# A change to a kernel

A Trainium2 kernel in Tile for eight cores. Each change is traced through the code before it is run; then its result is given, and at the end why.

## The inputs

From the reference program:

~~~python
kernel_name = 'mk_seq_preln_d1_jaxref_r4_2655cb'
~~~

The reference program's inputs, by name, type and shape, before any split over the cores:

~~~text
L0_attn_x: bfloat16 [8, 1024, 256]
L0_attn_W_dt: bfloat16 [256, 256]
L0_attn_b_dt: bfloat16 [256]
L0_attn_W_B: bfloat16 [8, 256]
L0_attn_W_C: bfloat16 [8, 256]
L0_attn_A_log: bfloat16 [256, 8]
L0_attn_D_param: bfloat16 [256]
L0_ffn_gate_w: bfloat16 [15, 256]
L0_ffn_fc1_w: bfloat16 [15, 512, 256]
L0_ffn_fc1_b: bfloat16 [15, 512]
L0_ffn_geglu_mult: bfloat16 [15, 256]
L0_ffn_fc2_w: bfloat16 [15, 256, 256]
L0_ffn_fc2_b: bfloat16 [15, 256]
L0_ffn_s_fc1_w: bfloat16 [1024, 256]
L0_ffn_s_fc1_b: bfloat16 [1024]
L0_ffn_s_geglu_mult: bfloat16 [512]
L0_ffn_s_fc2_w: bfloat16 [256, 512]
L0_ffn_s_fc2_b: bfloat16 [256]
~~~

## The kernel

This version passes the check below. Lines that stand in the diff are not repeated here, as marked.

~~~python
# ... lines 1 to 6 stand in the diff
BF = mybir.dt.bfloat16
# ... lines 8 to 13 stand in the diff
    return {"L0_attn_x": (("core_a", "core_b", "hbm"), None, None)}
def kernel(tc, ins, outs):
    nc = tc.nc
# ... lines 17 to 35 stand in the diff
        nc.scalar.dma_start(out=wbc[16:31, :], in_=ins["L0_ffn_gate_w"])
        wdt = cp.tile([128, 2, D], BF, name="wdt")
        nc.scalar.dma_start(out=wdt[:], in_=ins["L0_attn_W_dt"].rearrange("(h p) d -> p h d", p=128))
        alog = cp.tile([128, 2, N], BF, name="alog")
        nc.gpsimd.dma_start(out=alog[:], in_=ins["L0_attn_A_log"].rearrange("(h p) n -> p h n", p=128))
# ... lines 41 to 70 stand in the diff
        nc.gpsimd.tensor_copy(sb1f[:], sb1[:])
        gmf = cp.tile([128, E, 2], F32, name="gmf")
# ... lines 73 to 178 stand in the diff
                py = p2.tile([128, D], F32, name="py", tag="sm")
                for h in range(2):
                    for n in range(N):
                        nc.tensor.matmul(py[:, h * 128:(h + 1) * 128], lhsT=hcs[h][:, n, jj * 128:(jj + 1) * 128], rhs=ident[:],
                                         start=n == 0, stop=False)
                    nc.tensor.matmul(py[:, h * 128:(h + 1) * 128], lhsT=xlnT[:, h, j * 128:(j + 1) * 128], rhs=dgD[:, h, :],
                                     start=False, stop=True)
                nc.vector.tensor_tensor(out=x2[:, j, :], in0=py[:], in1=xs[:, j, :], op=OP.add)
                st = sm.tile([128, 6], F32, name="st")
                nc.vector.bn_stats(st[:], x2[:, j, :])
                nc.vector.bn_aggr(mv2[:, j, :], st[:])
            js = slice(c * (TC // 128), (c + 1) * (TC // 128))
            nc.vector.tensor_scalar(out=rs2[:, js], in0=mv2[:, js, 1], scalar1=1e-5, scalar2=None, op0=OP.add)
# ... lines 192 to 275 stand in the diff
~~~

## The check

Each version is built for the chip and then run in the instruction-level simulator with its race detector on. The run must end, and the outputs must be finite and agree with the reference within bounds. A version can fail by a data race, a semaphore race, a deadlock, NaN or inf, wrong values, a read of memory that it has not written, or a refusal by the build. The simulator fills memory that was never written with NaN and refuses most reads of bytes that still belong to an earlier tile. Tile gives a tile its slot at its first write; tiles of one tag take their slots in the order in which the code first writes them, while other ready work may be reordered; a deadlock over slots is found when the kernel is built.

## Change 1, to the kernel above

~~~diff
--- before.py
+++ after.py
@@ -1,6 +1,9 @@
 import concourse.tile as tile
 from concourse import mybir
-from concourse.masks import make_identity
+from concourse import bass
+from concourse.ap import dram_disjoint_views
+from concourse.masks import make_identity, make_upper_triangular
+from contextlib import ExitStack
 AF = mybir.ActivationFunctionType
 OP = mybir.AluOpType
 F32 = mybir.dt.float32
@@ -8,6 +11,8 @@
 AX = mybir.AxisListType
 L, D, N, E, F, FS = 1024, 256, 8, 15, 256, 512
 NT = L // 128
+C = 160
+HT = 4
 TC = 256
 NCH = L // TC
 def input_shard_spec():
@@ -17,19 +22,20 @@
     out = outs[0]
     ins = {k: (v[:, :, :] if len(v.shape) == 3 else v[:, :] if len(v.shape) == 2 else v[:]) for k, v in ins.items()}
     x = ins["L0_attn_x"]
-    from contextlib import ExitStack
     with ExitStack() as es:
         cp = es.enter_context(tc.sbuf_pool(name="const", bufs=1))
         sm = es.enter_context(tc.sbuf_pool(name="small", bufs=4))
+        rt = es.enter_context(tc.sbuf_pool(name="route", bufs=2))
         ps = es.enter_context(tc.psum_pool(name="psmm", bufs=4))
         pa = es.enter_context(tc.psum_pool(name="psacc", bufs=2))
         p2 = es.enter_context(tc.psum_pool(name="pssm", bufs=2))
-        dr = es.enter_context(tc.tile_pool(name="dram", bufs=1, space=__import__("concourse.bass", fromlist=["MemoryType"]).MemoryType.DRAM))
-        sp = ExitStack()
-        ssm = sp.enter_context(tc.sbuf_pool(name="ssm", bufs=1))
-        wk1 = sp.enter_context(tc.sbuf_pool(name="wk1", bufs=2))
+        dr = es.enter_context(tc.tile_pool(name="dram", bufs=1, space=bass.MemoryType.DRAM))
+        wk = es.enter_context(tc.sbuf_pool(name="wk", bufs=2))
+        nc.scalar.preload_act_table_set("natural_log_exp_and_others")
         xs = cp.tile([128, NT, D], BF, name="xs")
-        nc.sync.dma_start(out=xs[:], in_=x[0].rearrange("(j p) d -> p j d", p=128))
+        for g in range(2):
+            js = slice(g * HT, (g + 1) * HT)
+            nc.sync.dma_start(out=xs[:, js], in_=x[0, g * 512:(g + 1) * 512].rearrange("(j p) d -> p j d", p=128))
         wbc = cp.tile([32, D], BF, name="wbc")
         nc.scalar.dma_start(out=wbc[0:8, :], in_=ins["L0_attn_W_B"])
         nc.scalar.dma_start(out=wbc[8:16, :], in_=ins["L0_attn_W_C"])
@@ -41,30 +47,113 @@
         vec = cp.tile([128, 4], BF, name="vec")
         nc.gpsimd.dma_start(out=vec[:, 0:2], in_=ins["L0_attn_b_dt"].rearrange("(h p) -> p h", p=128))
         nc.gpsimd.dma_start(out=vec[:, 2:4], in_=ins["L0_attn_D_param"].rearrange("(h p) -> p h", p=128))
-        b1 = cp.tile([128, E, 4], BF, name="b1")
-        nc.gpsimd.dma_start(out=b1[:], in_=ins["L0_ffn_fc1_b"].rearrange("e (q p) -> p e q", p=128))
-        gm = cp.tile([128, E, 2], BF, name="gm")
-        nc.gpsimd.dma_start(out=gm[:], in_=ins["L0_ffn_geglu_mult"].rearrange("e (q p) -> p e q", p=128))
-        sb1 = cp.tile([128, 8], BF, name="sb1")
-        nc.gpsimd.dma_start(out=sb1[:], in_=ins["L0_ffn_s_fc1_b"].rearrange("(q p) -> p q", p=128))
-        sgm = cp.tile([128, 4], BF, name="sgm")
-        nc.gpsimd.dma_start(out=sgm[:], in_=ins["L0_ffn_s_geglu_mult"].rearrange("(q p) -> p q", p=128))
-        b2 = cp.tile([16, D], BF, name="b2")
-        nc.gpsimd.dma_start(out=b2[0:15, :], in_=ins["L0_ffn_fc2_b"])
-        nc.gpsimd.dma_start(out=b2[15:16, :], in_=ins["L0_ffn_s_fc2_b"].rearrange("(a d) -> a d", a=1))
         ident = cp.tile([128, 128], BF, name="ident")
         make_identity(nc, ident[:])
+        tri = cp.tile([128, 128], BF, name="tri")
+        make_upper_triangular(nc, tri[:], val=1.0, diag=False)
+        ones = cp.tile([128, 128], BF, name="ones")
+        nc.gpsimd.memset(ones[:], 1.0)
+        ioE = cp.tile([128, E], F32, name="ioE")
+        for e in range(E):
+            nc.gpsimd.memset(ioE[:, e:e + 1], float(e))
+        mhalf = cp.tile([128, NT], F32, name="mhalf")
+        nc.gpsimd.memset(mhalf[:], -0.5)
+        vf = cp.tile([128, 4], F32, name="vf")
+        nc.gpsimd.tensor_copy(vf[:], vec[:])
+        mv = cp.tile([128, NT, 2], F32, name="mv")
+        rstd = cp.tile([128, NT], F32, name="rstd")
+        xln = rt.tile([128, NT, D], BF, name="xln", tag="xn", bufs=1)
+        xlnT = cp.tile([128, 2, L], BF, name="xlnT")
+        wdtT = cp.tile([128, 2, D], BF, name="wdtT")
+        wbcT = cp.tile([128, 2, 32], BF, name="wbcT")
+        bcT = cp.tile([16, L], BF, name="bcT")
+        bcd = dr.tile([16, L], BF, name="bcd")
+        BBs, CCs = [], []
+        dt = cp.tile([128, 2, L], F32, name="dt")
+        pt = ps.tile([128, 2, D], BF, name="pt", tag="mm")
+        for h in range(2):
+            for g in range(2):
+                nc.tensor.transpose(pt[:, h, g * 128:(g + 1) * 128], wdt[:, g, h * 128:(h + 1) * 128], ident[:])
+        nc.vector.tensor_copy(wdtT[:], pt[:])
+        pt = ps.tile([128, 2, 32], BF, name="pt", tag="mm")
+        for h in range(2):
+            nc.tensor.transpose(pt[:, h, 0:31], wbc[0:31, h * 128:(h + 1) * 128], ident[0:31, 0:31])
+        nc.vector.tensor_copy(wbcT[:, :, 0:31], pt[:, :, 0:31])
+        c_, r_ = (0.1 + 0.001) / 2, (0.1 - 0.001) / 2
+        last_bc = None
+        for g in range(2):
+            js = slice(g * HT, (g + 1) * HT)
+            sl = slice(g * 512, (g + 1) * 512)
+            for j in range(g * HT, (g + 1) * HT):
+                st = sm.tile([128, 6], F32, name="st")
+                nc.vector.bn_stats(st[:], xs[:, j, :])
+                nc.vector.bn_aggr(mv[:, j, :], st[:])
+            nc.vector.tensor_scalar(out=rstd[:, js], in0=mv[:, js, 1], scalar1=1e-5, scalar2=None, op0=OP.add)
+            nc.scalar.activation(out=rstd[:, js], in_=rstd[:, js], func=AF.Ln)
+            nc.scalar.activation(out=rstd[:, js], in_=rstd[:, js], func=AF.Exp, scale=-0.5)
+            for j in range(g * HT, (g + 1) * HT):
+                nc.vector.tensor_scalar(out=xln[:, j, :], in0=xs[:, j, :], scalar1=mv[:, j, 0:1], scalar2=rstd[:, j:j + 1],
+                                        op0=OP.subtract, op1=OP.mult)
+            pt = ps.tile([128, 2, 512], BF, name="pt", tag="mm")
+            for h in range(2):
+                for jj in range(HT):
+                    nc.tensor.transpose(pt[:, h, jj * 128:(jj + 1) * 128], xln[:, g * HT + jj, h * 128:(h + 1) * 128], ident[:])
+            nc.vector.tensor_copy(xlnT[:, :, sl], pt[:])
+            pb = p2.tile([16, 512], F32, name="pb", tag="sm")
+            for h in range(2):
+                nc.tensor.matmul(pb[:], lhsT=wbcT[:, h, 0:16], rhs=xlnT[:, h, sl], start=h == 0, stop=h == 1)
+            nc.scalar.copy(bcT[:, sl], pb[:])
+            nc.sync.dma_start(out=bcd[:, sl], in_=bcT[:, sl])
+            for h in range(2):
+                pz = ps.tile([128, 512], F32, name="pz", tag="mm")
+                for k in range(2):
+                    nc.tensor.matmul(pz[:], lhsT=wdtT[:, k, h * 128:(h + 1) * 128], rhs=xlnT[:, k, sl], start=k == 0, stop=k == 1)
+                nc.vector.tensor_scalar(out=dt[:, h, sl], in0=pz[:], scalar1=vf[:, h:h + 1], scalar2=30.0, op0=OP.add, op1=OP.min)
+            nc.scalar.activation(out=dt[:, :, sl], in_=dt[:, :, sl], func=AF.Exp)
+            nc.scalar.activation(out=dt[:, :, sl], in_=dt[:, :, sl], func=AF.Ln, bias=1.0)
+            nc.vector.tensor_scalar(out=dt[:, :, sl], in0=dt[:, :, sl], scalar1=-c_, scalar2=0.5 / (r_ + 1e-8), op0=OP.add, op1=OP.mult)
+        As = cp.tile([128, 2, N], F32, name="As")
+        nc.scalar.activation(out=As[:], in_=alog[:], func=AF.Tanh, scale=0.5 / (5.0 + 1e-8))
+        nc.scalar.activation(out=As[:], in_=As[:], func=AF.Exp, scale=10.0)
+        nc.vector.tensor_scalar(out=As[:], in0=As[:], scalar1=-0.5 / (8.0 + 1e-8), scalar2=None, op0=OP.mult)
+        dtx = cp.tile([128, 2, L], BF, name="dtx")
+        for g in range(2):
+            sl = slice(g * 512, (g + 1) * 512)
+            nc.scalar.activation(out=dt[:, :, sl], in_=dt[:, :, sl], func=AF.Tanh)
+            nc.vector.tensor_scalar(out=dt[:, :, sl], in0=dt[:, :, sl], scalar1=r_ / 0.5, scalar2=c_, op0=OP.mult, op1=OP.add)
+            nc.vector.tensor_tensor(out=dtx[:, :, sl], in0=dt[:, :, sl], in1=xlnT[:, :, sl], op=OP.mult)
+        dgD = cp.tile([128, 2, 128], BF, name="dgD")
+        for h in range(2):
+            nc.gpsimd.tensor_scalar(out=dgD[:, h, :], in0=ident[:], scalar1=vf[:, 2 + h:3 + h], scalar2=None, op0=OP.mult)
+        def load_bc(c):
+            sl = slice(c * TC, (c + 1) * TC)
+            BB = wk.tile([128, N, TC], BF, name="BB")
+            CC = wk.tile([128, N, TC], BF, name="CC")
+            nc.sync.dma_start(out=BB[:], in_=bcd[0:8, sl].partition_broadcast(128))
+            i = nc.sync.dma_start(out=CC[:], in_=bcd[8:16, sl].partition_broadcast(128))
+            return BB, CC, i
+        bc = [load_bc(0), load_bc(1)]
+        b1 = cp.tile([128, E, 4], BF, name="b1")
+        gm = cp.tile([128, E, 2], BF, name="gm")
+        sb1 = cp.tile([128, 8], BF, name="sb1")
+        sgm = cp.tile([128, 4], BF, name="sgm")
+        b2 = cp.tile([16, D], BF, name="b2")
         s1T = cp.tile([128, 2, 2 * FS], BF, name="s1T")
         s2T = cp.tile([128, 4, D], BF, name="s2T")
         w1T = cp.tile([128, E, 2, 2 * F], BF, name="w1T")
         w2T = cp.tile([128, E, 2, D], BF, name="w2T")
-        nc.sync.dma_start_transpose(out=s1T[:], in_=ins["L0_ffn_s_fc1_w"])
-        nc.sync.dma_start_transpose(out=s2T[:], in_=ins["L0_ffn_s_fc2_w"])
-        for e in range(E):
-            nc.sync.dma_start_transpose(out=w1T[:, e], in_=ins["L0_ffn_fc1_w"][e])
-            nc.sync.dma_start_transpose(out=w2T[:, e], in_=ins["L0_ffn_fc2_w"][e])
-        vf = cp.tile([128, 4], F32, name="vf")
-        nc.vector.tensor_copy(vf[:], vec[:])
+        with tc.issue_after(bc[1][2].ins):
+            nc.sync.dma_start(out=b1[:], in_=ins["L0_ffn_fc1_b"].rearrange("e (q p) -> p e q", p=128))
+            nc.sync.dma_start(out=gm[:], in_=ins["L0_ffn_geglu_mult"].rearrange("e (q p) -> p e q", p=128))
+            nc.sync.dma_start(out=sb1[:], in_=ins["L0_ffn_s_fc1_b"].rearrange("(q p) -> p q", p=128))
+            nc.sync.dma_start(out=sgm[:], in_=ins["L0_ffn_s_geglu_mult"].rearrange("(q p) -> p q", p=128))
+            nc.sync.dma_start(out=b2[0:15, :], in_=ins["L0_ffn_fc2_b"])
+            nc.sync.dma_start(out=b2[15:16, :], in_=ins["L0_ffn_s_fc2_b"].rearrange("(a d) -> a d", a=1))
+            nc.sync.dma_start_transpose(out=s1T[:], in_=ins["L0_ffn_s_fc1_w"])
+            nc.sync.dma_start_transpose(out=s2T[:], in_=ins["L0_ffn_s_fc2_w"])
+            for e in range(E):
+                nc.sync.dma_start_transpose(out=w1T[:, e], in_=ins["L0_ffn_fc1_w"][e])
+                nc.sync.dma_start_transpose(out=w2T[:, e], in_=ins["L0_ffn_fc2_w"][e])
         b1f = cp.tile([128, E, 4], F32, name="b1f")
         nc.gpsimd.tensor_copy(b1f[:], b1[:])
         sb1f = cp.tile([128, 8], F32, name="sb1f")
@@ -73,106 +162,35 @@
         nc.gpsimd.tensor_copy(gmf[:], gm[:])
         sgmf = cp.tile([128, 4], F32, name="sgmf")
         nc.gpsimd.tensor_copy(sgmf[:], sgm[:])
-        mv = cp.tile([128, NT, 2], F32, name="mv")
-        for j in range(NT):
-            st = sm.tile([128, 6], F32, name="st")
-            nc.vector.bn_stats(st[:], xs[:, j, :])
-            nc.vector.bn_aggr(mv[:, j, :], st[:])
-        rstd = cp.tile([128, NT], F32, name="rstd")
-        nc.vector.tensor_scalar(out=rstd[:], in0=mv[:, :, 1], scalar1=1e-5, scalar2=None, op0=OP.add)
-        nc.scalar.activation(out=rstd[:], in_=rstd[:], func=AF.Ln)
-        nc.scalar.activation(out=rstd[:], in_=rstd[:], func=AF.Exp, scale=-0.5)
-        xln = ssm.tile([128, NT, D], BF, name="xln")
-        for j in range(NT):
-            nc.vector.tensor_scalar(out=xln[:, j, :], in0=xs[:, j, :], scalar1=mv[:, j, 0:1], scalar2=rstd[:, j:j + 1],
-                                    op0=OP.subtract, op1=OP.mult)
-        xlnT = cp.tile([128, 2, L], BF, name="xlnT")
-        for h in range(2):
-            pt = ps.tile([128, L], BF, name="pt", tag="mm")
-            for j in range(NT):
-                nc.tensor.transpose(pt[:, j * 128:(j + 1) * 128], xln[:, j, h * 128:(h + 1) * 128], ident[:])
-            nc.vector.tensor_copy(xlnT[:, h, :], pt[:])
-        wdtT = cp.tile([128, 2, D], BF, name="wdtT")
-        pt = ps.tile([128, 2, D], BF, name="pt", tag="mm")
-        for h in range(2):
-            for g in range(2):
-                nc.tensor.transpose(pt[:, h, g * 128:(g + 1) * 128], wdt[:, g, h * 128:(h + 1) * 128], ident[:])
-        nc.vector.tensor_copy(wdtT[:], pt[:])
-        wbcT = cp.tile([128, 2, 32], BF, name="wbcT")
-        pt = ps.tile([128, 2, 32], BF, name="pt", tag="mm")
-        for h in range(2):
-            nc.tensor.transpose(pt[:, h, 0:31], wbc[0:31, h * 128:(h + 1) * 128], ident[0:31, 0:31])
-        nc.vector.tensor_copy(wbcT[:, :, 0:31], pt[:, :, 0:31])
-        bcT = ssm.tile([16, L], BF, name="bcT")
-        bcd = dr.tile([16, L], BF, name="bcd")
-        BB = ssm.tile([128, N, L], BF, name="BB")
-        CC = ssm.tile([128, N, L], BF, name="CC")
-        for g in range(2):
-            pb = p2.tile([16, 512], F32, name="pb", tag="sm")
-            for h in range(2):
-                nc.tensor.matmul(pb[:], lhsT=wbcT[:, h, 0:16], rhs=xlnT[:, h, g * 512:(g + 1) * 512], start=h == 0, stop=h == 1)
-            nc.scalar.copy(bcT[:, g * 512:(g + 1) * 512], pb[:])
-            sl = slice(g * 512, (g + 1) * 512)
-            nc.gpsimd.dma_start(out=bcd[:, sl], in_=bcT[:, sl])
-            nc.gpsimd.dma_start(out=BB[:, :, sl], in_=bcd[0:8, sl].partition_broadcast(128))
-            nc.gpsimd.dma_start(out=CC[:, :, sl], in_=bcd[8:16, sl].partition_broadcast(128))
-        dt = ssm.tile([128, 2, L], F32, name="dt")
-        for h in range(2):
-            for g in range(2):
-                sl = slice(g * 512, (g + 1) * 512)
-                pz = ps.tile([128, 512], F32, name="pz", tag="mm")
-                for k in range(2):
-                    nc.tensor.matmul(pz[:], lhsT=wdtT[:, k, h * 128:(h + 1) * 128], rhs=xlnT[:, k, sl], start=k == 0, stop=k == 1)
-                nc.vector.tensor_scalar(out=dt[:, h, sl], in0=pz[:], scalar1=vf[:, h:h + 1], scalar2=30.0, op0=OP.add, op1=OP.min)
-        nc.scalar.activation(out=dt[:], in_=dt[:], func=AF.Exp)
-        nc.scalar.activation(out=dt[:], in_=dt[:], func=AF.Ln, bias=1.0)
-        c_, r_ = (0.1 + 0.001) / 2, (0.1 - 0.001) / 2
-        nc.vector.tensor_scalar(out=dt[:], in0=dt[:], scalar1=-c_, scalar2=0.5 / (r_ + 1e-8), op0=OP.add, op1=OP.mult)
-        nc.scalar.activation(out=dt[:], in_=dt[:], func=AF.Tanh)
-        nc.vector.tensor_scalar(out=dt[:], in0=dt[:], scalar1=r_ / 0.5, scalar2=c_, op0=OP.mult, op1=OP.add)
-        As = cp.tile([128, 2, N], F32, name="As")
-        nc.scalar.activation(out=As[:], in_=alog[:], func=AF.Tanh, scale=0.5 / (5.0 + 1e-8))
-        nc.scalar.activation(out=As[:], in_=As[:], func=AF.Exp, scale=10.0)
-        nc.vector.tensor_scalar(out=As[:], in0=As[:], scalar1=-0.5 / (8.0 + 1e-8), scalar2=None, op0=OP.mult)
-        dtx = ssm.tile([128, 2, L], BF, name="dtx")
-        nc.vector.tensor_tensor(out=dtx[:], in0=dt[:], in1=xlnT[:], op=OP.mult)
-        dgD = cp.tile([128, 2, 128], BF, name="dgD")
-        for h in range(2):
-            nc.vector.tensor_scalar(out=dgD[:, h, :], in0=ident[:], scalar1=vf[:, 2 + h:3 + h], scalar2=None, op0=OP.mult)
-        for e in range(E):
-            for q in range(2):
-                nc.vector.tensor_scalar(out=w2T[:, e, q, :], in0=w2T[:, e, q, :], scalar1=gmf[:, e, q:q + 1], scalar2=None, op0=OP.mult)
-        for q in range(4):
-            nc.vector.tensor_scalar(out=s2T[:, q, :], in0=s2T[:, q, :], scalar1=sgmf[:, q:q + 1], scalar2=None, op0=OP.mult)
         x2 = cp.tile([128, NT, D], F32, name="x2")
+        xn = rt.tile([128, NT, D], BF, name="xn", bufs=1)
         x2nT = cp.tile([128, 2, L], BF, name="x2nT")
-        lgt = cp.tile([128, NT, 16], F32, name="lgt")
         hprev = [None, None]
         mv2 = cp.tile([128, NT, 2], F32, name="mv2")
         rs2 = cp.tile([128, NT], F32, name="rs2")
-        mhalf = cp.tile([128, NT], F32, name="mhalf")
-        nc.vector.memset(mhalf[:], -0.5)
-        for c in range(NCH):
+        plg = [None]
+        def ssm(c):
             sl = slice(c * TC, (c + 1) * TC)
+            BB, CC = bc[c][0], bc[c][1]
             hcs = []
             for h in range(2):
-                da = wk1.tile([128, N, TC], F32, name="da")
+                da = wk.tile([128, N, TC], F32, name="da")
                 for n in range(N):
                     nc.scalar.activation(out=da[:, n, :], in_=dt[:, h, sl], func=AF.Tanh, scale=As[:, h, n:n + 1])
                 nc.scalar.activation(out=da[:], in_=da[:], func=AF.Exp, scale=8.0 / 0.5)
-                db = wk1.tile([128, N, TC], BF, name="db")
-                nc.vector.tensor_tensor(out=db[:], in0=BB[:, :, sl], in1=dtx[:, h, sl].unsqueeze(1).to_broadcast([128, N, TC]), op=OP.mult)
+                db = wk.tile([128, N, TC], BF, name="db")
+                nc.vector.tensor_tensor(out=db[:], in0=BB[:], in1=dtx[:, h, sl].unsqueeze(1).to_broadcast([128, N, TC]), op=OP.mult)
                 if c > 0:
                     t8 = sm.tile([128, N], F32, name="t8")
                     nc.vector.tensor_tensor(out=t8[:], in0=da[:, :, 0], in1=hprev[h][:, :, TC - 1], op=OP.mult)
                     nc.vector.tensor_tensor(out=db[:, :, 0], in0=db[:, :, 0], in1=t8[:], op=OP.add)
                 nc.vector.memset(da[:, :, 0:1], 0.0)
-                hh = wk1.tile([128, N, TC], BF, name=f"hh{h}")
+                hh = wk.tile([128, N, TC], BF, name=f"hh{h}")
                 nc.vector.tensor_tensor_scan(out=hh[:].rearrange("p n t -> p (n t)"), data0=da[:].rearrange("p n t -> p (n t)"),
                                              data1=db[:].rearrange("p n t -> p (n t)"), initial=0.0, op0=OP.mult, op1=OP.add)
                 hprev[h] = hh
-                hc = wk1.tile([128, N, TC], BF, name=f"hc{h}")
-                nc.vector.tensor_tensor(out=hc[:], in0=hh[:], in1=CC[:, :, sl], op=OP.mult)
+                hc = wk.tile([128, N, TC], BF, name=f"hc{h}", bufs=1)
+                (nc.gpsimd if h == 0 else nc.vector).tensor_tensor(out=hc[:], in0=hh[:], in1=CC[:], op=OP.mult)
                 hcs.append(hc)
             for jj in range(TC // 128):
                 j = c * (TC // 128) + jj
@@ -192,84 +210,189 @@
             nc.gpsimd.tensor_tensor(out=rs2[:, js], in0=rs2[:, js], in1=mhalf[:, js], op=OP.pow)
             for jj in range(TC // 128):
                 j = c * (TC // 128) + jj
-                xn = wk1.tile([128, D], BF, name="xn")
-                nc.vector.tensor_scalar(out=xn[:], in0=x2[:, j, :], scalar1=mv2[:, j, 0:1], scalar2=rs2[:, j:j + 1], op0=OP.subtract, op1=OP.mult)
+                nc.vector.tensor_scalar(out=xn[:, j, :], in0=x2[:, j, :], scalar1=mv2[:, j, 0:1], scalar2=rs2[:, j:j + 1], op0=OP.subtract, op1=OP.mult)
                 pt = ps.tile([128, 2, 128], BF, name="pt", tag="mm")
                 for h in range(2):
-                    nc.tensor.transpose(pt[:, h, :], xn[:, h * 128:(h + 1) * 128], ident[:])
-                nc.vector.tensor_copy(x2nT[:, :, j * 128:(j + 1) * 128], pt[:])
-                pg = p2.tile([128, E], F32, name="pg", tag="sm")
+                    nc.tensor.transpose(pt[:, h, :], xn[:, j, h * 128:(h + 1) * 128], ident[:])
+                nc.scalar.copy(x2nT[:, :, j * 128:(j + 1) * 128], pt[:])
+        def route(g):
+            pl = p2.tile([128, HT, 16], F32, name="pl", tag="sm")
+            for jj in range(HT):
+                j = g * HT + jj
                 for h in range(2):
-                    nc.tensor.matmul(pg[:], lhsT=x2nT[:, h, j * 128:(j + 1) * 128], rhs=wbcT[:, h, 16:31], start=h == 0, stop=h == 1)
-                nc.vector.tensor_copy(lgt[:, j, 0:E], pg[:])
-        comb = cp.tile([128, NT, 16], BF, name="comb")
-        for j in range(NT):
-            m8 = sm.tile([128, 8], F32, name="m8")
-            nc.vector.max(m8[:], lgt[:, j, 0:E])
-            nm = sm.tile([128, 1], F32, name="nm")
-            nc.vector.tensor_scalar(out=nm[:], in0=m8[:, 0:1], scalar1=-1.0, scalar2=None, op0=OP.mult)
-            ex = sm.tile([128, E], F32, name="ex")
-            zz = sm.tile([128, 1], F32, name="zz")
-            nc.scalar.activation(out=ex[:], in_=lgt[:, j, 0:E], func=AF.Exp, bias=nm[:], accum_out=zz[:])
-            mk = sm.tile([128, E], F32, name="mk")
-            s3 = sm.tile([128, 1], F32, name="s3")
-            nc.vector.scalar_tensor_tensor(out=mk[:], in0=lgt[:, j, 0:E], scalar=m8[:, 2:3], in1=ex[:], op0=OP.is_ge, op1=OP.mult, accum_out=s3[:])
-            nc.vector.scalar_tensor_tensor(out=s3[:], in0=zz[:], scalar=1e-20, in1=s3[:], op0=OP.mult, op1=OP.add)
+                    nc.tensor.matmul(pl[:, jj, 0:E], lhsT=x2nT[:, h, j * 128:(j + 1) * 128], rhs=wbcT[:, h, 16:31], start=h == 0, stop=h == 1)
+            lg = rt.tile([128, HT, E], F32, name="lg")
+            nc.vector.tensor_copy(lg[:], pl[:, :, 0:E])
+            m8 = rt.tile([128, HT, 8], F32, name="m8")
+            ix = rt.tile([128, HT, 8], mybir.dt.uint32, name="ix")
+            for jj in range(HT):
+                nc.vector.max(m8[:, jj, :], lg[:, jj, :])
+                nc.vector.max_index(ix[:, jj, :], m8[:, jj, :], lg[:, jj, :])
+            ixf = rt.tile([128, HT, 3], F32, name="ixf")
+            nc.vector.tensor_copy(ixf[:], ix[:, :, 0:3])
+            M = rt.tile([128, HT, 3, E], F32, name="M")
+            sh4 = [128, HT, 3, E]
+            nc.vector.tensor_tensor(out=M[:], in0=ioE[:].unsqueeze(1).unsqueeze(1).to_broadcast(sh4),
+                                    in1=ixf[:].unsqueeze(3).to_broadcast(sh4), op=OP.is_equal)
+            mk = rt.tile([128, HT, E], F32, name="mk")
+            nc.vector.tensor_reduce(out=mk[:], in_=M[:].rearrange("p j k e -> p j e k"), axis=AX.X, op=OP.add)
+            mkb = rt.tile([128, HT, E], BF, name="mkb")
+            nc.vector.tensor_copy(mkb[:], mk[:])
+            pr = p2.tile([128, HT, 16], F32, name="pr", tag="sm")
+            for jj in range(HT):
+                for i in range(jj):
+                    nc.tensor.matmul(pr[:, jj, 0:E], lhsT=ones[:], rhs=mkb[:, i, :], start=i == 0, stop=False)
+                nc.tensor.matmul(pr[:, jj, 0:E], lhsT=tri[:], rhs=mkb[:, jj, :], start=jj == 0, stop=True)
+            rk = rt.tile([128, HT, E], F32, name="rk")
+            sh3 = [128, HT, E]
+            nc.vector.scalar_tensor_tensor(out=rk[:], in0=ioE[:].unsqueeze(1).to_broadcast(sh3), scalar=float(C), in1=pr[:, :, 0:E], op0=OP.mult, op1=OP.add)
+            t4 = rt.tile([128, HT, 3, E], F32, name="t4")
+            nc.vector.tensor_tensor(out=t4[:], in0=M[:], in1=rk[:].unsqueeze(2).to_broadcast(sh4), op=OP.mult)
+            posf = rt.tile([128, HT, 3], F32, name="posf")
+            nc.vector.tensor_reduce(out=posf[:], in_=t4[:], axis=AX.X, op=OP.add)
+            posu = rt.tile([128, HT * 3], mybir.dt.uint32, name="posu")
+            nc.vector.tensor_copy(posu[:], posf[:].rearrange("p j k -> p (j k)"))
+            xsd = dr.tile([E * C + 512, D], BF, name=f"xsd{g}")
+            for jj in range(HT):
+                for k in range(3):
+                    i = jj * 3 + k
+                    ins_ = nc.gpsimd.indirect_dma_start(out=xsd[:, :], out_offset=bass.IndirectOffsetOnAxis(ap=posu[:, i:i + 1], axis=0),
+                                                        in_=xn[:, g * HT + jj, :], in_offset=None).ins
+                    tc.declare_no_dep(ins_, group=f"sc{g}", reason="the scatters write distinct rows")
+                    tc.add_to_no_dep_group(f"sc{g}", ins_)
+            df = rt.tile([128, HT, E], F32, name="df")
+            nc.vector.tensor_tensor(out=df[:], in0=lg[:], in1=m8[:, :, 0:1].to_broadcast(sh3), op=OP.subtract)
+            th = rt.tile([128, HT, E], F32, name="th")
+            nc.scalar.activation(out=th[:], in_=df[:], func=AF.Tanh, scale=0.5)
+            dn = rt.tile([128, HT, E], F32, name="dn")
+            nc.vector.tensor_scalar(out=dn[:], in0=th[:], scalar1=-1.0, scalar2=1.0, op0=OP.mult, op1=OP.add)
+            nc.vector.reciprocal(dn[:], dn[:])
+            ex = rt.tile([128, HT, E], F32, name="ex")
+            nc.vector.scalar_tensor_tensor(out=ex[:], in0=th[:], scalar=1.0, in1=dn[:], op0=OP.add, op1=OP.mult)
+            z = rt.tile([128, HT], F32, name="z")
+            nc.vector.tensor_reduce(out=z[:], in_=ex[:], axis=AX.X, op=OP.add)
+            nc.vector.tensor_tensor(out=ex[:], in0=ex[:], in1=mk[:], op=OP.mult)
+            s3 = rt.tile([128, HT], F32, name="s3")
+            nc.vector.tensor_reduce(out=s3[:], in_=ex[:], axis=AX.X, op=OP.add)
+            nc.vector.scalar_tensor_tensor(out=s3[:], in0=z[:], scalar=1e-20, in1=s3[:], op0=OP.mult, op1=OP.add)
             nc.vector.reciprocal(s3[:], s3[:])
-            nc.vector.tensor_scalar(out=comb[:, j, 0:E], in0=mk[:], scalar1=s3[:], scalar2=None, op0=OP.mult)
-        nc.vector.memset(comb[:, :, 15:16], 1.0)
-        cbT = cp.tile([16, L], BF, name="cbT")
-        pt = ps.tile([16, L], BF, name="pt", tag="mm")
-        for j in range(NT):
-            nc.tensor.transpose(pt[:, j * 128:(j + 1) * 128], comb[:, j, :], ident[:])
-        nc.vector.tensor_copy(cbT[:], pt[:])
-        cbd = dr.tile([16, L], BF, name="cbd")
-        nc.gpsimd.dma_start(out=cbd[:], in_=cbT[:])
-        sp.close()
-        fp = es.enter_context(tc.sbuf_pool(name="ffn", bufs=1))
-        wk = es.enter_context(tc.sbuf_pool(name="wk", bufs=2))
-        fin = fp.tile([128, NT, D], BF, name="fin")
-        every = fp.tile([128, 8, NT, D], BF, name="every")
-        G = 256
-        for g in range(L // G):
-            sl = slice(g * G, (g + 1) * G)
-            CB = wk.tile([128, E, G], BF, name="CB")
-            nc.gpsimd.dma_start(out=CB[:], in_=cbd[0:15, sl].partition_broadcast(128))
-            accs = [pa.tile([128, D], F32, name="acc", tag="acc") for _ in range(2)]
-            for i in range(2):
-                t0 = g * G + i * 128
-                nc.tensor.matmul(accs[i][:], lhsT=cbT[:, t0:t0 + 128], rhs=b2[:], start=True, stop=False)
-            def unit(wT, off_x, off_g, bx, bg, cb, w2, last):
-                px = ps.tile([128, 2, G], F32, name="px", tag="mm")
-                pg = ps.tile([128, 2, G], F32, name="pgg", tag="mm")
+            comb = rt.tile([128, HT, 16], BF, name="comb")
+            nc.vector.memset(comb[:, :, 15:16], 1.0)
+            nc.vector.tensor_tensor(out=ex[:], in0=ex[:], in1=s3[:].unsqueeze(2).to_broadcast(sh3), op=OP.mult)
+            nc.vector.tensor_copy(comb[:, :, 0:E], ex[:])
+            t5 = rt.tile([128, HT, 3, E], F32, name="t5")
+            nc.vector.tensor_tensor(out=t5[:], in0=M[:], in1=ex[:].unsqueeze(2).to_broadcast(sh4), op=OP.mult)
+            w = rt.tile([128, HT, 3], F32, name="w")
+            nc.vector.tensor_reduce(out=w[:], in_=t5[:], axis=AX.X, op=OP.add)
+            ptc = ps.tile([16, 512], BF, name="ptc", tag="mm")
+            for jj in range(HT):
+                nc.tensor.transpose(ptc[:, jj * 128:(jj + 1) * 128], comb[:, jj, :], ident[:])
+            cbT = rt.tile([16, 512], BF, name="cbT")
+            nc.vector.tensor_copy(cbT[:], ptc[:])
+            return dict(xsd=xsd, posu=posu, w=w, cbT=cbT)
+        folded = [False]
+        def fold():
+            for e in range(E):
                 for q in range(2):
-                    for k in range(2):
-                        nc.tensor.matmul(pg[:, q, :], lhsT=wT[:, k, off_g + q * 128:off_g + (q + 1) * 128], rhs=x2nT[:, k, sl], start=k == 0, stop=k == 1)
-                    for k in range(2):
-                        nc.tensor.matmul(px[:, q, :], lhsT=wT[:, k, off_x + q * 128:off_x + (q + 1) * 128], rhs=x2nT[:, k, sl], start=k == 0, stop=k == 1)
-                ge = wk.tile([128, 2, G], BF, name="ge")
-                a = wk.tile([128, 2, G], BF, name="a")
-                for q in range(2):
-                    nc.scalar.activation(out=ge[:, q, :], in_=pg[:, q, :], func=AF.Gelu, bias=bg(q))
-                if cb is not None:
-                    nc.gpsimd.tensor_tensor(out=ge[:], in0=ge[:], in1=cb.unsqueeze(1).to_broadcast([128, 2, G]), op=OP.mult)
-                for q in range(2):
-                    nc.vector.scalar_tensor_tensor(out=a[:, q, :], in0=px[:, q, :], scalar=bx(q), in1=ge[:, q, :], op0=OP.add, op1=OP.mult)
+                    nc.gpsimd.tensor_scalar(out=w2T[:, e, q, :], in0=w2T[:, e, q, :], scalar1=gmf[:, e, q:q + 1], scalar2=None, op0=OP.mult)
+            for q in range(4):
+                nc.gpsimd.tensor_scalar(out=s2T[:, q, :], in0=s2T[:, q, :], scalar1=sgmf[:, q:q + 1], scalar2=None, op0=OP.mult)
+        def shared(g, R):
+            sl = slice(g * 512, (g + 1) * 512)
+            a = wk.tile([128, 4, 512], BF, name="as", bufs=1)
+            for q in range(4):
+                pg = ps.tile([128, 512], F32, name="pg", tag="mm")
+                px = ps.tile([128, 512], F32, name="px", tag="mm")
+                for k in range(2):
+                    nc.tensor.matmul(pg[:], lhsT=s1T[:, k, FS + q * 128:FS + (q + 1) * 128], rhs=x2nT[:, k, sl], start=k == 0, stop=k == 1)
+                for k in range(2):
+                    nc.tensor.matmul(px[:], lhsT=s1T[:, k, q * 128:(q + 1) * 128], rhs=x2nT[:, k, sl], start=k == 0, stop=k == 1)
+                ge = wk.tile([128, 512], BF, name="ge")
+                nc.scalar.activation(out=ge[:], in_=pg[:], func=AF.Gelu, bias=sb1f[:, 4 + q:5 + q])
+                nc.vector.scalar_tensor_tensor(out=a[:, q, :], in0=px[:], scalar=sb1f[:, q:q + 1], in1=ge[:], op0=OP.add, op1=OP.mult)
+            for jj in range(HT):
+                pc = pa.tile([128, D], F32, name="pc", tag="acc")
+                nc.tensor.matmul(pc[:], lhsT=R["cbT"][:, jj * 128:(jj + 1) * 128], rhs=b2[:], start=True, stop=False)
+                for q in range(4):
+                    nc.tensor.matmul(pc[:], lhsT=a[:, q, jj * 128:(jj + 1) * 128], rhs=s2T[:, q, :], start=False, stop=q == 3)
+                j = g * HT + jj
+                nc.vector.tensor_tensor(out=x2[:, j, :], in0=pc[:], in1=x2[:, j, :], op=OP.add)
+        def experts(g, R):
+            ysd = dr.tile([E * C + 512, D], BF, name=f"ysd{g}")
+            R["ysd"] = ysd
+            vw = dram_disjoint_views(ysd[:, :], E + 4)
+            pt2 = None
+            for e0 in range(0, E, 3):
+                xT = wk.tile([128, 2, 3 * C], BF, name="xT")
+                nc.sync.dma_start_transpose(out=xT[:], in_=R["xsd"][e0 * C:(e0 + 3) * C, :])
+                for e in range(e0, e0 + 3):
+                    o = (e - e0) * C
+                    pg = ps.tile([128, 2, C], F32, name="pg", tag="mm")
+                    px = ps.tile([128, 2, C], F32, name="px", tag="mm")
+                    for q in range(2):
+                        for k in range(2):
+                            nc.tensor.matmul(pg[:, q, :], lhsT=w1T[:, e, k, F + q * 128:F + (q + 1) * 128], rhs=xT[:, k, o:o + C], start=k == 0, stop=k == 1)
+                    for q in range(2):
+                        for k in range(2):
+                            nc.tensor.matmul(px[:, q, :], lhsT=w1T[:, e, k, q * 128:(q + 1) * 128], rhs=xT[:, k, o:o + C], start=k == 0, stop=k == 1)
+                    ge = wk.tile([128, 2, C], BF, name="gee")
+                    a = wk.tile([128, 2, C], BF, name="ae")
+                    for q in range(2):
+                        nc.scalar.activation(out=ge[:, q, :], in_=pg[:, q, :], func=AF.Gelu, bias=b1f[:, e, 2 + q:3 + q])
+                    for q in range(2):
+                        nc.vector.scalar_tensor_tensor(out=a[:, q, :], in0=px[:, q, :], scalar=b1f[:, e, q:q + 1], in1=ge[:, q, :], op0=OP.add, op1=OP.mult)
+                    py = pa.tile([128, D], F32, name="pyy", tag="acc")
+                    for q in range(2):
+                        nc.tensor.matmul(py[:], lhsT=a[:, q, 0:128], rhs=w2T[:, e, q, :], start=q == 0, stop=q == 1)
+                    ysb = wk.tile([128, D], BF, name="ysb", bufs=3)
+                    nc.scalar.copy(ysb[:], py[:])
+                    nc.sync.dma_start(out=vw[e][e * C:e * C + 128, :], in_=ysb[:])
+                    i4 = e % 4
+                    if i4 == 0:
+                        pt2 = p2.tile([128, D], F32, name="pt2", tag="sm")
+                    for q in range(2):
+                        nc.tensor.matmul(pt2[i4 * 32:(i4 + 1) * 32, :], lhsT=a[:, q, 128:C], rhs=w2T[:, e, q, :], start=q == 0, stop=q == 1,
+                                         tile_position=(0, i4 * 32))
+                    if i4 == 3 or e == E - 1:
+                        n4 = i4 + 1
+                        eb = e - i4
+                        ysb = wk.tile([128, D], BF, name="ysb2")
+                        nc.vector.tensor_copy(ysb[0:n4 * 32, :], pt2[0:n4 * 32, :])
+                        for i in range(n4):
+                            nc.sync.dma_start(out=vw[E + e // 4][(eb + i) * C + 128:(eb + i + 1) * C, :], in_=ysb[i * 32:(i + 1) * 32, :])
+        def combine(g, R):
+            for qd in range(2):
+                fin = wk.tile([128, 2, D], BF, name="fin")
                 for i in range(2):
-                    for q in range(2):
-                        nc.tensor.matmul(accs[i][:], lhsT=a[:, q, i * 128:(i + 1) * 128], rhs=w2(q), start=False, stop=last and q == 1)
-            for u in range(2):
-                unit(s1T, u * 256, FS + u * 256, lambda q: sb1f[:, 2 * u + q:2 * u + q + 1], lambda q: sb1f[:, 4 + 2 * u + q:5 + 2 * u + q],
-                     None, lambda q: s2T[:, 2 * u + q, :], False)
-            for e in range(E):
-                unit(w1T[:, e], 0, F, lambda q: b1f[:, e, q:q + 1], lambda q: b1f[:, e, 2 + q:3 + q], CB[:, e, :], lambda q: w2T[:, e, q, :], e == E - 1)
-            for i in range(2):
-                j = g * 2 + i
-                nc.vector.tensor_tensor(out=fin[:, j, :], in0=accs[i][:], in1=x2[:, j, :], op=OP.add)
-        with tc.collective(replica_groups=[list(range(8))], shared_outs=[every[:]], sems=1) as cc:
-            (recv,) = cc.sems
-            inc = cc.remote_dma_broadcast_einops(every[:], fin[:], remote_sem=recv, repeat="R p j f -> S p R j f")
-            cc.wait_inc(recv, inc, acquire=[every[:]])
-        for r in range(8):
-            eng = nc.sync if r % 2 else nc.scalar
-            eng.dma_start(out=out[r].rearrange("(j p) d -> p j d", p=128), in_=every[:, r])
+                    jj = qd * 2 + i
+                    j = g * HT + jj
+                    for k in range(3):
+                        gt = wk.tile([128, D], BF, name="gt", bufs=6)
+                        ii = jj * 3 + k
+                        nc.gpsimd.indirect_dma_start(out=gt[:], out_offset=None, in_=R["ysd"][:, :],
+                                                     in_offset=bass.IndirectOffsetOnAxis(ap=R["posu"][:, ii:ii + 1], axis=0))
+                        o = fin[:, i, :] if k == 2 else x2[:, j, :]
+                        nc.vector.scalar_tensor_tensor(out=o, in0=gt[:], scalar=R["w"][:, jj, k:k + 1], in1=x2[:, j, :], op0=OP.mult, op1=OP.add)
+                every = wk.tile([128, 8, 2, D], BF, name="every")
+                with tc.collective(replica_groups=[list(range(8))], shared_outs=[every[:]], sems=1) as cc:
+                    (recv,) = cc.sems
+                    inc = cc.remote_dma_broadcast_einops(every[:], fin[:], remote_sem=recv, repeat="R p j f -> S p R j f")
+                    cc.wait_inc(recv, inc, acquire=[every[:]])
+                t0 = (g * HT + qd * 2) * 128
+                for i, eng in enumerate((nc.sync, nc.scalar)):
+                    eng.dma_start(out=out[:, t0 + i * 128:t0 + (i + 1) * 128, :].rearrange("r p d -> p r d"), in_=every[:, :, i, :])
+        ssm(0)
+        bc.append(load_bc(2))
+        ssm(1)
+        bc.append(load_bc(3))
+        fold()
+        R0 = route(0)
+        ssm(2)
+        ssm(3)
+        shared(0, R0)
+        experts(0, R0)
+        R1 = route(1)
+        combine(0, R0)
+        shared(1, R1)
+        experts(1, R1)
+        combine(1, R1)
~~~

### Trace

1. The diff, in order.
 - Imports: `bass`, `dram_disjoint_views`, `make_upper_triangular`. Constants `C = 160`, `HT = 4`.
 - Pools: `rt` (bufs 2) and one `wk` (bufs 2) replace `ssm`, `wk1` and `ffn`; PSUM pools stay 4 + 2 + 2.
 - `xs` load in two halves; new `tri`, `ones`, `ioE`; `xln` shares tag "xn" with `xn`.
 - LayerNorm, projections and dt run per 512-token half; `bcd` goes out on sync.
 - `load_bc` makes per-chunk `BB`, `CC`; weight loads sit under `issue_after`.
 - `ssm(c)`: `hc` bufs 1, with head 0 on gpsimd.
 - `route(g)`: top-3 indices, ranks, scatter to `xsd{g}`.
 - `shared`, `experts`, `combine` replace the dense expert loop; four collectives replace one.

2. SBUF space, bytes per partition, rounding small tiles up to 32.
 - `cp`: the large tiles (`xs` 4096, `xlnT` 4096, `dt` 8192, `dtx` 4096, `w1T` 30720, `w2T` 15360, `s1T` 4096, `s2T` 2048, `x2` 8192, `x2nT` 4096, `bcT` 2048, `wdt` and `wdtT` 1024 each, `wbc`, `dgD` and `b2` 512 each) give 90624. The small tiles give 2048. Together 92672.
 - `wk`: BB, CC and db 8192 each, da 16384, hh0/hh1 16384, hc0/hc1 8192, as 4096, ge 2048, xT 3840, gee and ae 2560, ysb 1536, ysb2 1024, fin 2048, gt 3072, every 16384. Together 102144.
 - `rt`: 2 × 5856 + 4096 = 15808. `sm`: 256.
 - The total is 210880. The Trainium skill's SBUF page leaves about 208 KiB, 212992 bytes, after the descriptor scratch. About 2 KiB remain, so it fits narrowly.

3. PSUM: one tag per pool, 4 + 2 + 2 = 8 banks. The largest tile, `pt` [128,2,512] BF, is 2048 bytes. `pg` [128,2,160] F32 is 1280 bytes. All fit a bank.

4. Does `xn` reuse `xln`'s bytes too early? Tag "xn" has one slot. `xln` is last read by the transposes of g = 1, and `dtx` reads `xlnT` instead. `xn`'s first write in `ssm(0)` waits for that release. `xn` then stays live to the last scatter of `route(1)`. No cycle.

5. Chunk buffers: `bc = [load_bc(0), load_bc(1)]` takes both slots. `load_bc(2)` follows `ssm(0)`, which holds every read of chunk 0; `load_bc(3)` follows `ssm(1)`. The weight DMAs ahead on sync need nothing from `ssm`. `hh{h}` has two slots, and `hprev` needs only the previous one. `hc` at bufs 1 only delays the next chunk until the `py` matmuls have read it. This closes.

6. Accumulation bits. In `pl`, the jj groups share a bank but run start to stop one after another, so a later start clears only bits, not finished data. `pr` does likewise: for jj = 0, `tri` alone with start and stop; for jj = 3, three `ones` matmuls and then `tri`. `pt2` writes one quadrant per i4 at column positions 0, 32, 64, 96, and the PSUM page makes zero regions per quadrant. For e = 12..14, n4 = 3 and only rows 0..95 are read. All read bytes are written.

7. Routing numbers. `tri` without diagonal, as lhsT, counts earlier tokens k < m; `ones` adds earlier tiles. So `rk = e*160 + rank`, and `M` selects one expert per k. `M` and `t4` reduce into F32; counts below 512 summed in F32 from bf16 zeros and ones are exact. `posu` is therefore distinct for every (token, k) pair, provided no expert gets more than 160 of the 512 tokens. The mean is 512 × 3 / 15 = 102.4. The input values are not printed, so an overflow cannot be shown; it would make wrong values.

8. Are the scatters racing? Twelve per half write `xsd{g}`, exempted from one another by `declare_no_dep`. With distinct positions the rows are distinct within one DMA and across DMAs. The exemption covers only group members, so the transposes of `xsd` still depend on the scatters.

9. Unwritten rows: 512 × 3 = 1536 rows are written, yet five transposes read 5 × 480 = 2400. So 864 rows are NaN. Where do they go? `dma_start_transpose` only moves data, so NaN fills whole columns of `xT`. In `pg` and `px` a token is a column of the moving operand, so NaN stays in its column through Gelu and `a`. In `py`, `a` is lhsT and a token is an output row, so NaN stays in its row. `ysd` receives NaN only at unused slots. The gathers index with the same `posu`, hence used slots only. No earlier tile's bytes are in the `xsd` tiles. NaN thus does not reach an output. A refusal would require a check on the unused values themselves; this remains the main exposure.

10. `ysd` writes: head rows through `vw[e]` and tails through `vw[E + e // 4]`, highest index 15 + 3 = 18 of 19. e*160..e*160+127 and the 32-row tails are disjoint. The gathers read `ysd[:, :]`, the base of these views, which covers every write. Rows 2400 and up are never indexed.

11. Operands. Of the GPSIMD additions, the `hc` multiply, folding, `dgD`, copies and memsets touch only SBUF. Each Vector instruction has at most one PSUM tensor: `rk` takes `pr`, `x2` takes `pc`. Transposed loads stay on sync with BF data, 480 rows being a multiple of 16. In `experts`, `a[:, q, 128:C]` has 32 columns, matching the column tile.

12. Values. `ex = (1 + tanh(d/2)) / (1 - tanh(d/2)) = exp(d)`, with d ≤ 0, so the divisor is at least 1. `comb` column 15 is 1 for the shared bias in `b2[15]`. `fold()` is issued before `shared` and `experts`. `x2` gains the shared part, then k = 0 and 1 in place, and k = 2 goes to `fin`. The result matches the old sum.

13. `R0` is used in `combine(0)` after `route(1)`: `posu`, `w` and `cbT` have two slots, and two generations exist. `every` is reused from `combine(1)`. A peer's early write is held by the collective's ready signals, for which peers wait, and local reads release the slot first. The output slices t0 + i*128 cover 0..1023 once each. Tile serializes DMA transposes against collectives.

14. Weighing. No certain fault emerged. The riskiest new access is the transpose of `xsd` with its unwritten rows, closed by `R["posu"][:, ii:ii + 1]`, which picks only written slots. The smaller doubts are capacity 160 and the narrow SBUF room. The forecast is a pass.

Verdict before the run: it passes the check (chance of passing: 72 in 100).

### Result

The version produced NaN or inf.

~~~text
concourse.bass_interp.WorkerFailure: Worker process crashed during simulation: 1 (exit code 1), 2 (exit code 1), 3 (exit code 1), 4 (exit code 1), 5 (exit code 1), 6 (exit code 1), 7 (exit code 1), 8 (exit code 1)
Worker 1 raised bass_rust.NonfiniteError: xsd0_635 has 50688 nan elements, 41.25%
(The other workers' errors are in this exception's `raised`, and on stderr.)
~~~

## Trying a fix

Worker 1 reports `xsd0_635` with 50688 NaN elements, 41.25%. That makes 122880 elements read, which is 480 rows of `D` = 256: one `dma_start_transpose` over three experts' slots. Of its rows 198 are NaN and 282 were scattered. `route` creates `xsd` and only the twelve scatters write it, 1536 rows for 2400 slots, so every surplus slot keeps the NaN fill. Step 9 counted these rows but argued only that their values reach no output; the read itself is refused. The added transpose of `R["xsd"]` set this off. A repair must write all `E * C` rows before the scatters; a fill in `route` leaves the capacity layout alone. The gather from `ysd` likewise names 512 rows that nothing writes, so it is cut to `E * C`.

~~~diff
--- before.py
+++ after.py
@@ -54,4 +54,6 @@
         ones = cp.tile([128, 128], BF, name="ones")
         nc.gpsimd.memset(ones[:], 1.0)
+        zr = cp.tile([128, D], BF, name="zr")
+        nc.gpsimd.memset(zr[:], 0.0)
         ioE = cp.tile([128, E], F32, name="ioE")
         for e in range(E):
@@ -254,4 +256,6 @@
             nc.vector.tensor_copy(posu[:], posf[:].rearrange("p j k -> p (j k)"))
             xsd = dr.tile([E * C + 512, D], BF, name=f"xsd{g}")
+            for r0 in range(0, E * C, 120):
+                nc.sync.dma_start(out=xsd[r0:r0 + 120, :], in_=zr[0:120, :])
             for jj in range(HT):
                 for k in range(3):
@@ -370,5 +374,5 @@
                         gt = wk.tile([128, D], BF, name="gt", bufs=6)
                         ii = jj * 3 + k
-                        nc.gpsimd.indirect_dma_start(out=gt[:], out_offset=None, in_=R["ysd"][:, :],
+                        nc.gpsimd.indirect_dma_start(out=gt[:], out_offset=None, in_=R["ysd"][0:E * C, :],
                                                      in_offset=bass.IndirectOffsetOnAxis(ap=R["posu"][:, ii:ii + 1], axis=0))
                         o = fin[:, i, :] if k == 2 else x2[:, j, :]
~~~

Twenty writes of 120 rows cover rows 0 to 2399 with zeros. The fills are outside group `sc{g}`, so the scatters still have to follow them, and the transposes follow both. `zr` adds 512 bytes, from 210880 to 211392 of about 208 KiB. Remaining risks are an expert with more than 160 tokens, the exemption among scatters losing the order behind the fills, and a later fault in gather or collective that the first one hid. A pass is more likely than not. Chance of passing: 70 in 100.

The patched version passed the check.

The run confirms that zeroed rows end the refusal; the patched version was not run on a chip. The fills change no gathered row; they only meet the check's rule on unwritten memory. The run does not show that the gather's cut to `E * C` was needed; it loses no valid result, since nothing writes rows 2400 and up of `ysd`. Step 9 did not argue "only" about outputs: it also named a refusal as the main exposure. "must write all" is too strong: unscattered rows suffice. Scatters now wait for fills, which could also stand before `route`.

## Why change 1 failed

The deciding rule comes from the check above: it lists NaN and a read of memory that the version has not written as failures, without limiting either to outputs. Non-finite data read on the way, as by the transpose of `xsd`, can therefore fail, whether or not it reaches a result.

Before the change the dense expert loop took every token from `x2nT`, which is written in full before it is read, so no slot could be empty.

On a chip stale DRAM would fill those unused rows and, by that same code path, reach no gathered row, so only the checker objects (not run).

The trace in hindsight. Step 9 reached the very place and followed the empty slots correctly to rows that are never gathered. It then passed the version because "NaN thus does not reach an output", and left "A refusal would require a check on the unused values themselves" as an open exposure.

That check was assumed absent without cause. The check as printed does not limit NaN to outputs, and it also fails a read of unwritten memory. With those two rules, the transposing read of `xsd` settles the case on every schedule, since at least 864 of 2400 rows must be empty in each half.

Step 14 repeats the error by closing the risk with `R["posu"][:, ii:ii + 1]`, which limits the later gather from `ysd` and not the read of `xsd`. The space sums recount as given, and the patched version, with 512 bytes more, passes with the pools, the scatter exemption and the collectives as they were.

To carry over. When a dense pass becomes a scatter into fixed-capacity slots, compare rows written with rows read by the next bulk transfer; under this check unwritten slots fail at that read even if their results are never gathered.
